# A change to a kernel

A Trainium2 kernel in raw Bass. Each change is traced through the code before it is run; then its result is given, and at the end why.

## The inputs

From the reference program:

~~~python
kernel_name = 'mk_gnn_preln_d4_gnn_r64_c431f0'
~~~

The reference program's inputs, by name, type and shape:

~~~text
x: float32 [50000, 128]
src: int32 [25000]
dst: int32 [25000]
edge_attr_128: float32 [25000, 128]
L0_gnn_W1: float32 [128, 128]
L0_gnn_b1: float32 [128]
L0_gnn_W2: float32 [128, 128]
L0_gnn_b2: float32 [128]
L0_gnn_gamma: float32 [128]
L0_gnn_beta: float32 [128]
L1_gnn_Wl1: float32 [128, 512]
L1_gnn_Wr1: float32 [128, 512]
L1_gnn_att1: float32 [4, 128]
L1_gnn_b1: float32 [128]
L1_gnn_g1: float32 [128]
L1_gnn_be1: float32 [128]
L1_gnn_Wl2: float32 [128, 512]
L1_gnn_Wr2: float32 [128, 512]
L1_gnn_att2: float32 [4, 128]
L1_gnn_b2: float32 [128]
L1_gnn_g2: float32 [128]
L1_gnn_be2: float32 [128]
L2_gnn_W_n: float32 [4, 128, 64]
L2_gnn_a_src: float32 [4, 64]
L2_gnn_a_dst: float32 [4, 64]
L2_gnn_mlp_W1: float32 [256, 256]
L2_gnn_mlp_b1: float32 [256]
L2_gnn_mlp_W2: float32 [256, 128]
L2_gnn_mlp_b2: float32 [128]
~~~

## The kernel

This version passes the check below. Parts that the changes do not touch are left out, as marked.

~~~python
import numpy as np
from contextlib import ExitStack
import concourse.bass as bass
from concourse import mybir
F32 = mybir.dt.float32
I32 = mybir.dt.int32
ALU = mybir.AluOpType
ACT = mybir.ActivationFunctionType
AX = mybir.AxisListType
P = 128
D = 128
H = 4
SUB = 4
TILE = P * SUB
K = 7
# ... lines 16 to 28 left out
class Phase:
    def __init__(self, nc, name):
        self.nc, self.name, self.stack, self.used = nc, name, ExitStack(), []
# ... lines 32 to 34 left out
    def __exit__(self, *error):
        if error[0] is None:
# ... lines 37 to 44 left out
    def ps(self, name, shape, dt=F32):
        return self.stack.enter_context(self.nc.psum_tensor(self.name + name, shape, dt))
# ... lines 47 to 50 left out
    def sbs(self, name, shape, dt=F32, n=K):
        return [self.sb(f"{name}{k}", shape, dt) for k in range(n)]
# ... lines 53 to 63 left out
    nt, flat = g.NTE, g.EP // P
    with Phase(nc, "prepare_indices_") as m:
        idx = g.idx
        nxt = m.sb("nxt", [P, nt, SUB], I32)
        dstf, nxtf, same, lastf = (m.sb(n, [P, nt, SUB]) for n in ("dstf", "nxtf", "same", "lastf"))
        rowi = m.sb("rowi", [P, 3, flat], I32)
        rowf = m.sb("rowf", [P, 3, flat])
        keep = m.sb("keep", [P, 2, flat])
        loaded, loaded_rows, steps = m.sem("loaded"), m.sem("loaded_rows"), m.sem("steps")
        idx_made, keep_made, stored = m.sem("idx_made"), m.sem("keep_made"), m.sem("stored")
        with nc.Block() as block:
            @block.sync
            def _(sp):
                tiles = lambda x: x.rearrange("t p s -> p t s")
                with nc.allow_non_contiguous_dma("four indices a run"):
                    sp.dma_start(idx[:, :, 0:4], tiles(g.src_t)).then_inc(loaded, 16)
                    sp.dma_start(idx[:, :, 4:8], tiles(g.dst_t)).then_inc(loaded, 16)
                    sp.dma_start(nxt[:, :, :], tiles(g.nxt_t)).then_inc(loaded, 16)
                for j, row in enumerate((g.dst_r, g.prev_r, g.next_r)):
                    sp.dma_start(rowi[:, j, :], row.rearrange("o (p j) -> (o p) j", p=P)).then_inc(loaded_rows, 16)
                sp.wait_ge(keep_made, 1)
                sp.dma_start(g.KEEP.rearrange("o (p j) -> (o p) j", p=P), keep[:, 0, :]).then_inc(stored, 16)
                sp.dma_start(g.KEEPN.rearrange("o (p j) -> (o p) j", p=P), keep[:, 1, :]).then_inc(stored, 16)
                sp.wait_ge(idx_made, 1)
                sp.dma_start(g.IDX.rearrange("t p s -> p t s"), idx[:, :, :]).then_inc(stored, 16)
                sp.wait_ge(stored, 3 * 16)
            @block.vector
            def _(dve):
                count = [0]
                def step(instruction):
                    count[0] += 1
                    instruction.then_inc(steps, 1)
                    dve.wait_ge(steps, count[0])
                dve.wait_ge(loaded_rows, 3 * 16)
                step(dve.tensor_copy(rowf[:, :, :], rowi[:, :, :]))
                dve.tensor_tensor(keep[:, 0, :], rowf[:, 0, :], rowf[:, 1, :], ALU.is_equal)
                dve.tensor_tensor(keep[:, 1, :], rowf[:, 0, :], rowf[:, 2, :], ALU.is_equal).then_inc(keep_made, 1)
                dve.wait_ge(loaded, 3 * 16)
                dve.tensor_copy(dstf[:, :, :], idx[:, :, 4:8])
                dve.memset(idx[:, :, 12:16], 0)
                step(dve.tensor_copy(nxtf[:, :, :], nxt[:, :, :]))
                step(dve.tensor_tensor(same[:, :, :], dstf[:, :, :], nxtf[:, :, :], ALU.is_equal))
                step(dve.scalar_tensor_tensor(out=lastf[:, :, :], in0=same[:, :, :], scalar=float(g.NP), in1=dstf[:, :, :],
                                              op0=ALU.mult, op1=ALU.add))
                dve.tensor_copy(idx[:, :, 8:12], lastf[:, :, :]).then_inc(idx_made, 1)
def wait_alone(eng, sem, value, own):
    eng.wait_ge(sem, value)
    eng.sem_inc(own, 1)
def gather(pool, out, table, index):
    return pool.indirect_dma_start(out=out, out_offset=None, in_=table,
                                   in_offset=bass.IndirectOffsetOnAxis(ap=index, axis=0))
def scatter_last(pool, table, index, rows, bound):
    return pool.indirect_dma_start(out=table, out_offset=bass.IndirectOffsetOnAxis(ap=index, axis=0),
                                   in_=rows, in_offset=None, bounds_check=bound, oob_is_err=False)
def make_identity(pool, ident, made, cleared):
    pool.memset(ident[:, :], 0.0).then_inc(cleared, 1)
    pool.wait_ge(cleared, 1)
# ... lines 121 to 128 stand in the diff
        self.std_done, self.rstd_done, self.shift_done = (m.sem(f"{name}_{n}") for n in ("std_done", "rstd_done", "shift_done"))
    def take_stats(self, dve, x, k):
        for a in range(SUB):
            last = dve.bn_stats(out=self.stats[k][:, a, :], in_=x[:, a, :])
        last.then_inc(self.stats_done, 1)
    def moments(self, dve, k, done):
        dve.wait_ge(self.stats_done, done)
        dve.sem_inc(self.own, 1)
        for a in range(SUB):
            last = dve.bn_aggr(out=self.mv[k][:, a, :], in_=self.stats[k][:, a, :])
        last.then_inc(self.mv_done, 1)
    def root(self, act, k, done, eps):
        act.wait_ge(self.mv_done, done)
        act.activation(self.std[k][:, :], self.mv[k][:, :, 1], ACT.Sqrt, bias=eps[:, :]).then_inc(self.std_done, 1)
    def scales(self, dve, k, done):
        self.invert(dve, k, done)
        self.shifts(dve, k, done)
    def invert(self, dve, k, done):
        dve.wait_ge(self.std_done, done)
        dve.reciprocal(self.rstd[k][:, :], self.std[k][:, :]).then_inc(self.rstd_done, 1)
    def shifts(self, dve, k, done):
        dve.wait_ge(self.rstd_done, done)
        dve.scalar_tensor_tensor(out=self.shift[k][:, :], in0=self.mv[k][:, :, 0], scalar=-1.0, in1=self.rstd[k][:, :],
                                 op0=ALU.mult, op1=ALU.mult).then_inc(self.shift_done, 1)
    def apply(self, act, out, x, k, func):
        for a in range(SUB):
            last = act.activation(out[:, a, :], x[:, a, :], func,
                                  bias=self.shift[k][:, a:a + 1], scale=self.rstd[k][:, a:a + 1])
        return last
def past(eng, sem, value):
    if not isinstance(value, int) or value > 0:
        eng.wait_ge(sem, value)
def pipeline(eng, bodies, tiles, steps):
    def at(t, i, first):
        for lag, step in steps:
            k = t - lag
            if 0 <= k < tiles:
                step(k, i)
            elif k < 0 and not first:
                step(tiles + k, i - 1)
    for t in range(tiles):
        at(t, 0, True)
    if bodies > 1:
        with eng.Fori(1, bodies) as i:
            for t in range(tiles):
                at(t, i, False)
    for t in range(tiles, tiles + max(lag for lag, _ in steps)):
        at(t, bodies - 1, True)
def slot(k):
    return 2 if k == K - 1 else k % 2
def slot_before(k, i):
    earlier = [j for j in range(k) if slot(j) == slot(k)]
    if earlier:
        return earlier[-1], i
    return max(j for j in range(K) if slot(j) == slot(k)), i - 1
def rows_freed(eng, scattered, start, k, i):
    kb, ib = slot_before(k, i)
    if not isinstance(ib, int) or ib >= 0:
        eng.wait_ge(scattered[kb], (ib + 1) * 64 + start)
def slot_uses(k, i):
    return i if slot(k) == 2 else i * (K // 2) + k // 2
def slot_tiles(slot):
    return (K + 1 - slot) // 2
def run_bodies(eng, nb, body):
    with eng.Fori(0, nb) as i:
        body(i)
def turns(k, i):
    return i * (NB // RING) + k // RING
def node_stream(sp, nb, load, freed, store, lag):
    def load_next(k, i):
        if k < NB - RING or not isinstance(i, int) or i < nb - 1:
            freed(k, i)
            load((k + RING) % NB, i + (k + RING) // NB)
    for k in range(RING):
        load(k, 0)
    for t in range(NB):
        load_next(t, 0)
        if t >= lag:
            store(t - lag, 0)
    if nb > 2:
        with sp.Fori(1, nb - 1) as i:
            for t in range(NB):
                load_next(t, i)
# ... lines 212 to 216 left out
def gine_edges(nc, g):
    nb = g.NTE // K
    fills = g.NP // (TILE * K)
    with Phase(nc, "gine_edges_") as m:
        ident, eps, zero = m.sb("ident", [P, P]), m.sb("eps", [P, 1]), m.sb("zero", [P, K * TILE])
        idx = m.sbs("idx", [P, 16], I32)
        hs, ea, msg = m.sbs("hs", [P, SUB, D]), m.sbs("ea", [P, SUB, D]), m.sbs("msg", [P, SUB, D])
        keep, msgT, sumT, rows = (m.sbs(n, [P, TILE]) for n in ("keep", "msgT", "sumT", "rows"))
        turned = [m.ps(f"turned{j}", [P, TILE]) for j in range(2)]
        back = [m.ps(f"back{j}", [P, TILE]) for j in range(2)]
        norm = Norm(m, "norm")
# ... lines 228 to 234 left out
        with nc.Block() as block:
# ... lines 236 to 279 left out
            def _(dve):
# ... lines 281 to 284 left out
                def moments(k, i):
                    dve.wait_ge(hs_in[k], i * 64 + (64 + hs0))
                    norm.take_stats(dve, hs[k], k)
                    norm.moments(dve, k, i * K + k + 1)
                def scan(k, i):
                    n = i * K + k
                    dve.wait_ge(msgT_made, n + 1)
                    past(dve, scanned, n)
                    dve.tensor_tensor_scan(sumT[k][:, :], keep[k][:, :], msgT[k][:, :],
                                           sumT[k - 1][:, TILE - 1:TILE], ALU.mult, ALU.add).then_inc(scanned, 1)
                def add(k, i):
                    norm.scales(dve, k, i * K + k + 1)
                    dve.wait_ge(h_made, i * K + k + 1)
                    dve.wait_ge(tile_in[k], (i + 1) * 32)
                    dve.tensor_tensor(msg[k][:, :, :], hs[k][:, :, :], ea[k][:, :, :], ALU.add).then_inc(msg_made, 1)
                pipeline(dve, nb, K, [(0, moments), (1, scan), (0, add)])
            @block.tensor
            def _(pe):
                pe.wait_ge(ident_made, 1)
                def turn(k, i):
                    n = i * K + k
                    pe.wait_ge(msg_made, n + 1)
                    past(pe, msgT_made, n - 1 if k else n)
                    for s in range(SUB):
                        last = pe.transpose(turned[k % 2][:, s * P:(s + 1) * P], msg[k][:, s, :], ident[:, :])
                    last.then_inc(msgT_psum, 1)
                def turn_back(k, i):
                    n = i * K + k
                    pe.wait_ge(scanned, n + 1)
                    past(pe, rows_made, n - 1 if k else n)
                    for s in range(SUB):
                        last = pe.transpose(back[k % 2][:, s * P:(s + 1) * P], sumT[k][:, s * P:(s + 1) * P], ident[:, :])
                    last.then_inc(back_psum, 1)
                pipeline(pe, nb, K, [(1, turn_back), (0, turn)])
            @block.scalar
            def _(act):
                act.wait_ge(eps_set, 1)
                def normalize(k, i):
                    act.wait_ge(norm.shift_done, i * K + k + 1)
                    norm.apply(act, hs[k], hs[k], k, ACT.Relu).then_inc(h_made, 1)
                def copy_turned(k, i):
                    act.wait_ge(msgT_psum, i * K + k + 1)
                    act.activation(msgT[k][:, :], turned[k % 2][:, :], ACT.Relu).then_inc(msgT_made, 1)
                def copy_back(k, i):
                    act.wait_ge(back_psum, i * K + k + 1)
                    past(act, agg_out[k], i * 64 + agg0)
                    act.activation(rows[k][:, :], back[k % 2][:, :], ACT.Copy).then_inc(rows_made, 1)
                pipeline(act, nb, K, [
                    (0, lambda k, i: norm.root(act, k, i * K + k + 1, eps)),
                    (1, copy_back), (0, normalize), (0, copy_turned)])
def gine_mlp(nc, g):
    nb = g.NTN // NB
    rows_each = g.NP // P
    flat = lambda t: t[:, :, :].rearrange("p a d -> p (a d)")
    with Phase(nc, "gine_mlp_") as m:
        ident = m.sb("ident", [P, P])
        w1, w2, b1, b2 = m.sb("w1", [D, D]), m.sb("w2", [D, D]), m.sb("b1", [D, 1]), m.sb("b2", [D, 1])
        gamma, beta, eps = m.sb("gamma", [D, 1]), m.sb("beta", [D, 1]), m.sb("eps", [P, 1])
        x, agg, h, s = (m.sbs(n, [P, SUB, D]) for n in ("x", "agg", "h", "s"))
        sT, hidT, yT = m.sbs("sT", [P, TILE]), m.sbs("hidT", [P, TILE]), m.sbs("yT", [P, TILE])
        y_stats, y_mv, y_std = m.sb("y_stats", [P, g.NTN, 6]), m.sb("y_mv", [P, 2]), m.sb("y_std", [P, 1])
# ... lines 346 to 352 stand in the diff
            m.sem(n) for n in ("h_made", "s_made", "turned_done", "sT_made", "hid_done", "hidT_made", "y_done", "yT_made", "y_measured"))
        own, steps, y_root, mv_ready = m.sem("own"), m.sem("steps"), m.sem("y_root"), m.sem("mv_ready")
        with nc.Block() as block:
            @block.sync
            def _(sp):
                def load(k, i):
                    r, n = k % RING, i * NB + k
                    sp.dma_start(x[r][:, :, :], node_rows(g.x, n)).then_inc(tile_in[r], 16)
                    sp.dma_start(agg[r][:, :, :], node_rows(g.AGG, n)).then_inc(tile_in[r], 16)
                    if k == 0 and isinstance(i, int) and i == 0:
                        for dst, src in ((w1, g.w1T), (w2, g.w2T), (b1, g.b1), (b2, g.b2), (gamma, g.gamma), (beta, g.beta)):
                            sp.dma_start(dst[:, :], src).then_inc(weights_in, 16)
                    if k == 6 and isinstance(i, int) and i == 0:
                        sp.wait_ge(self_made, 1)
                        sp.dma_start(g.POS.rearrange("(p j) w -> p j w", p=P), self_row[:, :, :]).then_inc(self_out, 16)
                def freed(k, i):
                    sp.wait_ge(s_made, i * NB + k + 1)
                def store(k, i):
                    r, n = k % RING, i * NB + k
                    sp.wait_ge(yT_made, n + 1)
                    sp.dma_start(g.YT[bass.ds(n, 1), :, :].rearrange("t p j -> (t p) j"), yT[r][:, :]).then_inc(y_out[r], 16)
                node_stream(sp, nb, load, freed, store, 5)
                for r in range(RING):
                    sp.wait_ge(y_out[r], 16 * turns(r, nb))
            @block.gpsimd
            def _(pool):
                make_identity(pool, ident, ident_made, cleared)
                def add(k, i):
                    r, n = k % RING, i * NB + k
                    past(pool, turned_done, n + 1 - RING)
                    pool.wait_ge(h_made, n + 1)
                    pool.tensor_tensor(flat(s[r]), flat(h[r]), flat(agg[r]), ALU.add).then_inc(s_made, 1)
                pool.iota(self_row[:, :, :], pattern=[[1, rows_each], [0, 16]], base=0, channel_multiplier=rows_each).then_inc(self_made, 1)
                pool.iota(edge_row[:, :, :, :], pattern=[[TILE, g.NTE], [1, 2], [0, 16]], base=g.NP, channel_multiplier=SUB).then_inc(edge_made, 1)
                for n in range(g.NTN):
                    add(n % NB, n // NB)
                    if n == 0:
                        pool.wait_ge(edge_made, 1)
                        wait_alone(pool, self_out, 16, steps_own)
                    e, c = n // 2, n % 2
                    scatter_last(pool, g.POS[:, :], g.idx[:, e, 8 + c:9 + c], edge_row[:, e, c, :], g.NP - 1).then_inc(g.placed, 16)
                pool.wait_ge(g.placed, 16 * g.NTN)
            @block.vector
            def _(dve):
                dve.memset(eps[:, :], EPS).then_inc(eps_set, 1)
                dve.wait_ge(weights_in, 6 * 16)
                def take_stats(k, i):
                    r = k % RING
                    dve.wait_ge(tile_in[r], 32 * (turns(k, i) + 1))
                    norm.take_stats(dve, x[r], r)
                def copy_y(k, i):
                    r, n = k % RING, i * NB + k
                    dve.wait_ge(y_done, n + 1)
                    past(dve, y_out[r], 16 * turns(k, i))
                    dve.tensor_scalar(yT[r][:, :], y[k % 2][:, :], b2[:, :], None, ALU.add).then_inc(yT_made, 1)
                def measure_y(k, i):
                    n = i * NB + k
                    dve.wait_ge(yT_made, n + 1)
                    dve.bn_stats(out=y_stats[:, bass.ds(n, 1), :].rearrange("p t c -> p (t c)"), in_=yT[k % RING][:, :]).then_inc(y_measured, 1)
                pipeline(dve, nb, NB, [
                    (0, take_stats),
                    (9, copy_y),
                    (1, lambda k, i: norm.moments(dve, k % RING, i * NB + k + 1)),
                    (3, lambda k, i: norm.scales(dve, k % RING, i * NB + k + 1)),
# ... lines 417 to 429 left out
                dve.reciprocal(y_std[:, :], y_std[:, :]).then_inc(steps, 1)
                dve.wait_ge(steps, 1)
                dve.tensor_tensor(g.bn_scale[:, :], y_std[:, :], gamma[:, :], ALU.mult).then_inc(steps, 1)
                dve.wait_ge(steps, 2)
                dve.tensor_tensor(g.bn_shift[:, :], y_mv[:, 0:1], g.bn_scale[:, :], ALU.mult).then_inc(steps, 1)
                dve.wait_ge(steps, 3)
                dve.tensor_tensor(g.bn_shift[:, :], beta[:, :], g.bn_shift[:, :], ALU.subtract)
            @block.tensor
            def _(pe):
                pe.wait_ge(ident_made, 1)
                pe.wait_ge(weights_in, 6 * 16)
                def turn(k, i):
                    r, n = k % RING, i * NB + k
                    pe.wait_ge(s_made, n + 1)
                    past(pe, sT_made, n - 1)
                    for a in range(SUB):
                        last = pe.transpose(turned[k % 2][:, a * P:(a + 1) * P], s[r][:, a, :], ident[:, :])
                    last.then_inc(turned_done, 1)
                def first(k, i):
                    n = i * NB + k
                    pe.wait_ge(sT_made, n + 1)
                    past(pe, hidT_made, n - 1)
                    pe.matmul(hid[k % 2][:, :], w1[:, :], sT[k % RING][:, :], start=True, stop=True).then_inc(hid_done, 1)
                def second(k, i):
                    n = i * NB + k
                    pe.wait_ge(hidT_made, n + 1)
                    past(pe, yT_made, n - 1)
                    pe.matmul(y[k % 2][:, :], w2[:, :], hidT[k % RING][:, :], start=True, stop=True).then_inc(y_done, 1)
                pipeline(pe, nb, NB, [(0, turn), (1, first), (2, second)])
            @block.scalar
            def _(act):
                act.wait_ge(eps_set, 1)
                act.wait_ge(weights_in, 6 * 16)
                def normalize(k, i):
                    r, n = k % RING, i * NB + k
                    act.wait_ge(norm.shift_done, n + 1)
                    past(act, s_made, n + 1 - RING)
                    norm.apply(act, h[r], x[r], r, ACT.Relu).then_inc(h_made, 1)
                def copy_turned(k, i):
                    n = i * NB + k
                    act.wait_ge(turned_done, n + 1)
                    past(act, hid_done, n + 1 - RING)
                    act.activation(sT[k % RING][:, :], turned[k % 2][:, :], ACT.Copy).then_inc(sT_made, 1)
                def hidden(k, i):
                    n = i * NB + k
                    act.wait_ge(hid_done, n + 1)
                    past(act, y_done, n + 1 - RING)
                    act.activation(hidT[k % RING][:, :], hid[k % 2][:, :], ACT.Relu, bias=b1[:, :]).then_inc(hidT_made, 1)
                pipeline(act, nb, NB, [
                    (0, lambda k, i: norm.root(act, k % RING, i * NB + k + 1, eps)),
                    (2, normalize), (4, copy_turned), (6, hidden)])
                act.wait_ge(mv_ready, 1)
                act.activation(y_std[:, :], y_mv[:, 1:2], ACT.Sqrt, bias=eps[:, :]).then_inc(y_root, 1)
def gine_finish(nc, g):
    nb = g.NTN // NB
    with Phase(nc, "gine_finish_") as m:
        ident, eps = m.sb("ident", [P, P]), m.sb("eps", [P, 1])
        x, yT, bT = m.sbs("x", [P, SUB, D]), m.sbs("yT", [P, TILE]), m.sbs("bT", [P, TILE])
        x1, h1, x1_beta = (m.sbs(n, [P, SUB, D]) for n in ("x1", "h1", "x1_beta"))
# ... lines 489 to 495 stand in the diff
        with nc.Block() as block:
            @block.sync
            def _(sp):
                for a in range(SUB):
                    broadcast_rows(sp, beta[:, a, :], g.conv_norms[1][2], beta_in)
                def load(k, i):
                    r, n = k % RING, i * NB + k
                    sp.dma_start(x[r][:, :, :], node_rows(g.x, n)).then_inc(tile_in[r], 16)
                    sp.dma_start(yT[r][:, :], g.YT[bass.ds(n, 1), :, :].rearrange("t p j -> (t p) j")).then_inc(tile_in[r], 16)
                def freed(k, i):
                    sp.wait_ge(x1_made, i * NB + k + 1)
                def store(k, i):
                    r, n = k % RING, i * NB + k
                    sp.wait_ge(h1_made, n + 1)
                    sp.wait_ge(shifted_made, n + 1)
                    sp.dma_start(node_rows(g.X, n), x1_beta[r][:, :, :]).then_inc(out[r], 16)
                    sp.dma_start(node_rows(g.H, n), h1[r][:, :, :]).then_inc(out[r], 16)
                node_stream(sp, nb, load, freed, store, 4)
                for r in range(RING):
                    sp.wait_ge(out[r], 32 * turns(r, nb))
            @block.gpsimd
            def _(pool):
                make_identity(pool, ident, ident_made, cleared)
                pool.wait_ge(beta_in, 16 * SUB)
                def add_beta(k, i):
                    r, n = k % RING, i * NB + k
                    wait_alone(pool, x1_made, n + 1, own)
                    past(pool, out[r], 32 * turns(k, i))
                    pool.tensor_tensor(x1_beta[r][:, :, :], x1[r][:, :, :], beta[:, :, :], ALU.add).then_inc(shifted_made, 1)
                pool.iota(edge_row[:, :, :, :], pattern=[[TILE, g.NTE], [1, 2], [0, 16]], base=g.NP + 2, channel_multiplier=SUB).then_inc(edge_made, 1)
                for n in range(g.NTN):
                    add_beta(n % NB, n // NB)
                    if n == 0:
                        wait_alone(pool, edge_made, 1, own)
                    e, s = n // 2, n % 2
                    scatter_last(pool, g.POS[:, :], g.idx[:, e, 10 + s:11 + s], edge_row[:, e, s, :], g.NP - 1).then_inc(g.placed, 16)
                pool.wait_ge(g.placed, 32 * g.NTN)
            @block.tensor
            def _(pe):
                pe.wait_ge(ident_made, 1)
                def turn(k, i):
                    r, n = k % RING, i * NB + k
                    pe.wait_ge(bT_made, n + 1)
                    past(pe, x1_made, n + 1 - RING)
                    for a in range(SUB):
                        last = pe.transpose(rows[r][:, a, :], bT[r][:, a * P:(a + 1) * P], ident[:, :])
                    last.then_inc(rows_done, 1)
                pipeline(pe, nb, NB, [(0, turn)])
            @block.vector
            def _(dve):
                dve.memset(eps[:, :], EPS).then_inc(eps_set, 1)
                def add(k, i):
                    r = k % RING
                    dve.wait_ge(rows_done, i * NB + k + 1)
                    past(dve, out[r], 32 * turns(k, i))
                    dve.tensor_tensor(x1[r][:, :, :], rows[r][:, :, :], x[r][:, :, :], ALU.add).then_inc(x1_made, 1)
                def take_stats(k, i):
                    dve.wait_ge(x1_made, i * NB + k + 1)
                    norm.take_stats(dve, x1[k % RING], k % RING)
                pipeline(dve, nb, NB, [
                    (0, add),
                    (1, lambda k, i: norm.moments(dve, k % RING, i * NB + k + 1)),
                    (3, lambda k, i: norm.scales(dve, k % RING, i * NB + k + 1)),
                    (0, take_stats)])
            @block.scalar
            def _(act):
# ... lines 562 to 567 left out
                def normalize(k, i):
                    r = k % RING
                    act.wait_ge(norm.shift_done, i * NB + k + 1)
                    past(act, out[r], 32 * turns(k, i))
                    norm.apply(act, h1[r], x1[r], r, ACT.Relu).then_inc(h1_made, 1)
                pipeline(act, nb, NB, [
                    (0, batch_norm),
                    (3, lambda k, i: norm.root(act, k % RING, i * NB + k + 1, eps)),
                    (5, normalize)])
def conv_logits(nc, g, layer):
    nb = g.NTE // K
    with Phase(nc, f"conv_logits{layer}_") as m:
        ident, wr, att = m.sb("ident", [P, P]), m.sb("wr", [D, H * D]), m.sb("att", [D, H, 32])
        mean = m.sb("mean", [D, H])
        idx = m.sbs("idx", [P, 16], I32)
        hs, hd, hdT = m.sbs("hs", [P, SUB, D]), m.sbs("hd", [P, SUB, D]), m.sbs("hdT", [P, TILE], n=3)
        sloped, leaky = m.sbs("sloped", [P, TILE], n=2 * H), m.sbs("leaky", [P, TILE], n=2 * H)
        logit = [m.sbs(f"logit{j}_", [P, TILE], n=3) for j in range(2)]
        hsT_ps, hdT_ps = m.ps("hsT_ps", [P, TILE]), m.ps("hdT_ps", [P, TILE])
        z = [m.ps(f"z{h}", [P, TILE]) for h in range(H)]
        dots = [m.ps(f"dots{j}", [P, TILE]) for j in range(2)]
# ... lines 589 to 733 left out
def edge_softmax(nc, g, layer, self_loops, share):
    J = g.EP // CH
    with Phase(nc, f"edge_softmax{layer}_") as m:
# ... lines 737 to 744 left out
        row, col = m.ps("row", [1, P]), m.ps("col", [P, 1])
# ... lines 746 to 750 left out
        with nc.Block() as block:
# ... lines 752 to 766 left out
            def _(dve):
# ... lines 768 to 820 left out
                step(dve.reciprocal(total[:, :], total[:, :]))
# ... lines 822 to 847 left out
def conv_aggregate(nc, g, layer):
    nb = g.NTE // K
    with Phase(nc, f"conv_aggregate{layer}_") as m:
        ident = m.sb("ident", [P, P])
        idx = m.sbs("idx", [P, 16], I32)
        alphaT, keep = m.sbs("alphaT", [H, TILE]), m.sbs("keep", [P, TILE])
        alpha, diff = m.sbs("alpha", [P, SUB * H], n=3), m.sbs("diff", [P, TILE], n=3)
        part, sumT, rows = m.sbs("part", [P, SUB, D], n=3), m.sbs("sumT", [P, TILE], n=3), m.sbs("rows", [P, TILE])
        y = [m.ps(f"y{s}", [P, H * D]) for s in range(SUB)]
        alpha_ps, partT, back = m.ps("alpha_ps", [P, SUB * H]), m.ps("partT", [P, TILE]), m.ps("back", [P, TILE])
# ... lines 858 to 931 left out
                    past(act, y_done, SUB * (n - 1))
                    act.activation(diff[slot(k)][:, :], g.diffT[:, bass.ds(n * TILE, TILE)], ACT.Copy).then_inc(diff_copied, 1)
                def copy_rows(k, i):
                    act.wait_ge(back_done, i * K + k + 1)
                    past(act, agg_out[k], i * 64 + agg0)
                    act.activation(rows[k][:, :], back[:, :], ACT.Copy).then_inc(rows_made, 1)
                pipeline(act, nb, K, [(0, copy_alpha), (0, copy_diff), (4, copy_rows)])
            @block.vector
            def _(dve):
                for j in range(3):
                    dve.memset(sumT[j][:, TILE - 1:TILE], 0.0).then_inc(tail_set, 1)
                dve.wait_ge(tail_set, 3)
                def weigh(k, i):
                    n = i * K + k
                    dve.wait_ge(alpha_made, n + 1)
                    past(dve, partT_done, n - 1)
                    for pair in range(2):
                        for h in range(H):
                            if h:
                                dve.wait_ge(part_step, (H - 1) * (2 * n + pair) + h)
                            for s in (2 * pair, 2 * pair + 1):
                                if h == 0:
                                    dve.wait_ge(y_done, SUB * n + s + 1)
                                a = alpha[slot(k)][:, s * H + h:s * H + h + 1]
                                yh, out = y[s][:, h * D:(h + 1) * D], part[slot(k)][:, s, :]
                                if h == 0:
                                    last = dve.tensor_scalar(out, yh, a, None, ALU.mult)
                                else:
                                    last = dve.scalar_tensor_tensor(out=out, in0=yh, scalar=a, in1=out, op0=ALU.mult, op1=ALU.add)
                            last.then_inc(part_made if h == H - 1 else part_step, 1)
                def scan(k, i):
                    n = i * K + k
                    dve.wait_ge(partT_done, n + 1)
                    past(dve, scanned, n)
                    past(dve, back_done, n - 1)
                    before = sumT[slot(k - 1 if k else K - 1)]
                    dve.tensor_tensor_scan(sumT[slot(k)][:, :], keep[k][:, :], partT[:, :], before[:, TILE - 1:TILE],
                                           ALU.mult, ALU.add).then_inc(scanned, 1)
                pipeline(dve, nb, K, [(3, scan), (1, weigh)])
def conv_nodes(nc, g, layer, final):
    nb = g.NTN // NB
    bias_in, gamma_in, beta_in = g.conv_norms[layer]
    flat = lambda t: t[:, :, :].rearrange("p a d -> p (a d)")
    at = lambda step: lambda n: step(n % NB, n // NB)
    with Phase(nc, f"conv_nodes{layer}_") as m:
        ident, eps = m.sb("ident", [P, P]), m.sb("eps", [P, 1])
        gamma, beta = m.sb("gamma", [P, D]), None if final else m.sb("beta", [P, TILE])
        bias, bias_mean, ones = m.sb("bias", [1, TILE]), m.sb("bias_mean", [1, 1]), m.sb("ones", [1, P])
        h, agg = m.sbs("h", [P, SUB, D]), m.sbs("agg", [P, SUB, D])
        x = m.sbs("x", [P, SUB, D]) if final else None
        hT = m.sbs("hT", [P, TILE], n=2)
        base, scaled, res = (m.sbs(n, [P, SUB, D]) for n in ("base", "scaled", "res"))
        squares = m.sbs("squares", [P, SUB, D])
        power, std, rstd = (m.sbs(n, [P, SUB]) for n in ("power", "std", "rstd"))
        h_out = m.sbs("h_out", [P, SUB, D]) if final else res
        x_out, b2 = (m.sbs("x_out", [P, SUB, D]), m.sb("b2", [P, TILE])) if final else (None, None)
        pos = None if final else m.sb("pos", [P, g.NTE, 2, 16], I32)
# ... lines 989 to 995 stand in the diff
        squared, std_made, rstd_made = (m.sem(n) for n in ("squared", "std_made", "rstd_made"))
        scaled_made, sum_made, all_made = (m.sem(n) for n in ("scaled_made", "sum_made", "all_made"))
        own = m.sem("own")
        n_in, n_out = (48, 32) if final else (32, 16)
        n_weights = 1 + 2 * SUB
        with nc.Block() as block:
            @block.sync
            def _(sp):
                broadcast_rows(sp, gamma[:, :], gamma_in, weights_in)
                for a in range(SUB):
                    if not final:
                        broadcast_rows(sp, beta[:, a * D:(a + 1) * D], beta_in, weights_in)
                    else:
                        broadcast_rows(sp, b2[:, a * D:(a + 1) * D], g.mb2, weights_in)
                    sp.dma_start(bias[:, a * D:(a + 1) * D], bias_in).then_inc(weights_in, 16)
                def load(k, i):
                    r, n = k % RING, i * NB + k
                    sp.dma_start(h[r][:, :, :], node_rows(g.H, n)).then_inc(tile_in[r], 16)
                    sp.dma_start(agg[r][:, :, :], node_rows(g.AGG, n)).then_inc(tile_in[r], 16)
                    if final:
                        sp.dma_start(x[r][:, :, :], node_rows(g.X, n)).then_inc(tile_in[r], 16)
                def freed(k, i):
                    sp.wait_ge(base_made, i * NB + k + 1)
                    sp.wait_ge(o_done, i * NB + k + 1)
                def store(k, i):
                    r, n = k % RING, i * NB + k
                    sp.wait_ge(all_made, n + 1)
                    sp.dma_start(node_rows(g.H, n), h_out[r][:, :, :]).then_inc(out[r], 16)
                    if final:
                        sp.wait_ge(x_made, n + 1)
                        sp.dma_start(node_rows(g.X, n), x_out[r][:, :, :]).then_inc(out[r], 16)
                node_stream(sp, nb, load, freed, store, 8 if final else 5)
                for r in range(RING):
                    sp.wait_ge(out[r], n_out * turns(r, nb))
            @block.gpsimd
            def _(pool):
                make_identity(pool, ident, ident_made, cleared)
                pool.wait_ge(weights_in, 16 * n_weights)
                def make_base(k, i):
                    r, n = k % RING, i * NB + k
                    past(pool, sum_made, n + 1 - RING)
                    wait_alone(pool, tile_in[r], n_in * (turns(k, i) + 1), own)
                    pool.tensor_tensor(flat(base[r]), flat(h[r]), flat(x[r]) if final else beta[:, :], ALU.add).then_inc(base_made, 1)
                def add_base(k, i):
                    r, n = k % RING, i * NB + k
                    pool.wait_ge(scaled_made, n + 1)
                    pool.wait_ge(base_made, n + 1)
                    past(pool, all_made, n + 1 - RING)
                    past(pool, x_made, n + 1 - RING)
                    pool.tensor_tensor(flat(res[r]), flat(scaled[r]), flat(base[r]), ALU.add).then_inc(sum_made, 1)
                def add_bias(k, i):
                    r, n = k % RING, i * NB + k
                    pool.wait_ge(sum_made, n + 1)
                    past(pool, out[r], n_out * turns(k, i))
                    pool.tensor_tensor(flat(x_out[r]), flat(res[r]), b2[:, :], ALU.add).then_inc(x_made, 1)
                if final:
                    sweep(g.NTN, [(lag, at(step)) for lag, step in [(0, make_base), (3, add_base), (4, add_bias)]])
# ... lines 1053 to 1084 left out
            def _(dve):
# ... lines 1086 to 1098 left out
                def invert(k, i):
                    dve.wait_ge(std_made, i * NB + k + 1)
                    dve.reciprocal(rstd[k % RING][:, :], std[k % RING][:, :]).then_inc(rstd_made, 1)
                def scale(k, i):
                    r, n = k % RING, i * NB + k
                    dve.wait_ge(rstd_made, n + 1)
                    past(dve, sum_made if final else all_made, n + 1 - RING)
                    for a in range(SUB):
                        last = dve.scalar_tensor_tensor(out=scaled[r][:, a, :], in0=o_ps[n % 4][:, a, :], scalar=rstd[r][:, a:a + 1],
# ... lines 1108 to 1114 left out
                def last_stats(k, i):
                    dve.wait_ge(sum_made, i * NB + k + 1)
                    last_norm.take_stats(dve, res[k % RING], k % RING)
                steps = [(0, copy_turned), (2, invert), (2, scale)]
                if final:
                    steps += [
                        (4, last_stats),
                        (4, lambda k, i: last_norm.moments(dve, k % RING, i * NB + k + 1)),
                        (5, lambda k, i: last_norm.invert(dve, k % RING, i * NB + k + 1)),
                        (5, lambda k, i: last_norm.shifts(dve, k % RING, i * NB + k + 1))]
# ... lines 1125 to 1128 left out
            def _(act):
# ... lines 1130 to 1137 left out
                def root(k, i):
# ... lines 1139 to 1141 left out
                    act.activation(std[r][:, :], power[r][:, :], ACT.Sqrt, bias=eps[:, :], scale=1.0 / D).then_inc(std_made, 1)
# ... lines 1143 to 1147 left out
                def last_normalize(k, i):
                    r, n = k % RING, i * NB + k
                    act.wait_ge(last_norm.shift_done, n + 1)
                    past(act, out[r], n_out * turns(k, i))
                    last_norm.apply(act, h_out[r], res[r], r, ACT.Relu).then_inc(all_made, 1)
                steps = [(1, square), (1, root)]
                if final:
                    steps += [
                        (5, lambda k, i: last_norm.root(act, k % RING, i * NB + k + 1, eps)),
# ... lines 1157 to 1168 left out
def gat_logits(nc, g):
    N, M = g.NTE, g.NTN
    flat = lambda t: t[:, :, :].rearrange("p a d -> p (a d)")
    with Phase(nc, "gat_logits_") as m:
# ... lines 1173 to 1175 left out
        hs, hd, hdT = m.sbs("hs", [P, SUB, D]), m.sbs("hd", [P, SUB, D]), m.sbs("hdT", [P, TILE], n=2)
        sloped, logit = m.sbs("sloped", [H, TILE], n=2), m.sbs("logit", [H, TILE], n=2)
        x, x3, h4, total = (m.sbs(n, [P, SUB, D], n=4) for n in ("x", "x3", "h4", "total"))
        hsT_ps, hdT_ps = ([m.ps(f"{n}{j}", [P, TILE]) for j in range(2)] for n in ("hsT_ps", "hdT_ps"))
        e_ps, c_ps = [m.ps(f"e_ps{j}", [H, TILE]) for j in range(2)], m.ps("c_ps", [P, D])
        norm = Norm(m, "norm")
# ... lines 1182 to 1189 left out
        with nc.Block() as block:
# ... lines 1191 to 1252 left out
            def _(act):
# ... lines 1254 to 1262 left out
                def normalize(d):
                    act.wait_ge(norm.shift_done, d + 1)
                    past(act, h4_out[d % 4], 16 * (d // 4))
                    past(act, total_made, d - 3)
                    norm.apply(act, h4[d % 4], x3[d % 4], d % 7, ACT.Relu).then_inc(h4_made, 1)
                for t in range(M + 5):
                    if t % 2 == 0:
                        lane(t // 2, N, [(0, copy_dst), (1, slope)])
                    lane(t, M, [(1, lambda d: norm.root(act, d % 7, d + 1, eps)), (3, normalize)])
            @block.vector
            def _(dve):
# ... lines 1274 to 1300 left out
                def take_stats(d):
                    dve.wait_ge(x3_made, d + 1)
                    norm.take_stats(dve, x3[d % 4], d % 7)
# ... lines 1304 to 1307 left out
                dense = [(4, add_h4), (0, add), (1, lambda d: norm.moments(dve, d % 7, d + 1)), (0, take_stats),
                         (2, lambda d: norm.scales(dve, d % 7, d + 1))]
# ... lines 1310 to 1313 left out
def gat_aggregate(nc, g):
    N = g.NTE
    flat = lambda t: t[:, :, :].rearrange("p a d -> p (a d)")
    with Phase(nc, "gat_aggregate_") as m:
        ident, eps = m.sb("ident", [P, P]), m.sb("eps", [P, 1])
        w1, w2, b1 = m.sb("w1", [P, 2, HID]), m.sb("w2", [P, 2, D]), m.sb("b1", [P, 2])
        alphaT, keep = m.sbs("alphaT", [H, TILE], n=4), m.sbs("keep", [P, TILE], n=4)
        alpha, part, sumT = m.sbs("alpha", [P, SUB * H], n=3), m.sbs("part", [P, SUB, HID], n=2), m.sbs("sumT", [P, 2, TILE], n=3)
        headsT, hidT = m.sbs("headsT", [P, 2, TILE], n=2), m.sbs("hidT", [P, 2, TILE], n=2)
        xd, x3, h4, base = m.sbs("xd", [P, SUB, D], n=7), m.sbs("x3", [P, SUB, D], n=4), m.sbs("h4", [P, SUB, D], n=4), m.sbs("base", [P, SUB, D], n=3)
        pos = m.sb("pos", [P, N, SUB // 2, 16], I32)
        y = [m.ps(f"y{j}", [P, 2, HID]) for j in range(2)]
        partT, hid = ([m.ps(f"{n}{j}", [P, TILE]) for j in range(2)] for n in ("partT", "hid"))
        o, alpha_ps = m.ps("o", [P, SUB, D]), m.ps("alpha_ps", [P, SUB * H])
        norm = Norm(m, "norm")
# ... lines 1329 to 1336 left out
        with nc.Block() as block:
# ... lines 1338 to 1410 left out
            def _(act):
# ... lines 1412 to 1426 left out
                def normalize(n):
                    act.wait_ge(norm.shift_done, n + 1)
                    past(act, h4_out[n % 4], 16 * (n // 4))
                    past(act, base_made, n - 3)
                    norm.apply(act, h4[n % 4], x3[n % 4], n % 7, ACT.Relu).then_inc(h4_made, 1)
                sweep(N, [(0, copy_alpha), (2, relu_heads), (3, hidden), (5, lambda n: norm.root(act, n % 7, n + 1, eps)), (6, normalize)])
            @block.vector
            def _(dve):
# ... lines 1435 to 1459 left out
                def take_stats(n):
                    dve.wait_ge(x3_made, n + 1)
                    norm.take_stats(dve, x3[n % 4], n % 7)
# ... lines 1463 to 1466 left out
                sweep(N, [(2, scan), (1, weigh), (5, lambda n: norm.moments(dve, n % 7, n + 1)), (4, add), (7, add_h4),
                          (5, lambda n: norm.scales(dve, n % 7, n + 1)), (4, take_stats)])
def mean_edges(nc, g):
    N = g.NTE
    table, col = g.H4, 12
    with Phase(nc, "mean_edges_") as m:
        hs, sumT, rows = m.sbs("hs", [P, SUB, D], n=7), m.sbs("sumT", [P, TILE], n=3), m.sbs("rows", [P, SUB, D], n=7)
        keep, base = m.sbs("keep", [P, TILE], n=4), m.sbs("base", [P, SUB, D], n=6)
        two, counts, half = m.sb("two", [1, TILE]), m.sbs("counts", [1, TILE], n=2), m.sbs("half", [P, SUB], n=2)
        turned, back, counts_ps = ([m.ps(f"{n}{j}", [P, TILE]) for j in range(2)] for n in ("turned", "back", "counts_ps"))
# ... lines 1477 to 1482 left out
        with nc.Block() as block:
# ... lines 1484 to 1527 left out
            def _(dve):
# ... lines 1529 to 1542 left out
                def finish(n):
                    dve.wait_ge(counted, n + 1)
                    dve.reciprocal(half[n % 2][:, :], counts_ps[n % 2][:, 0:SUB]).then_inc(half_made, 1)
# ... lines 1546 to 1556 left out
        before = self.counted.get(id(sems), 0)
# ... lines 1558 to 1623 left out
    before, after = np.append(np.int32(-1), dst[:-1]), np.append(dst[1:], np.int32(-1))
# ... lines 1625 to 1655 left out
~~~

## The check

Each version is built for the chip and then run in the instruction-level simulator with its race detector on. The run must end, and the outputs must be finite and agree with the reference within bounds. A version can fail by a data race, a semaphore race, a deadlock, NaN or inf, wrong values, a read of memory that it has not written, or a refusal by the build. The simulator fills memory that was never written with NaN and refuses most reads of bytes that still belong to an earlier tile. The race detector takes semaphore waits and drains, with what follows from them, as order. Queue order serves between TensorE's matmuls and transposes, except in the row-tile case below; on another engine it does not order a compute instruction's write after an earlier compute instruction's read, whatever the distance. It also counts as data races, when nothing orders them, two engines on one PSUM bank and 32-partition quadrant, reads included; two matmuls from different row tiles of one tiling mode into one bank and quadrant; and two Pool instructions in which different Q7 cores both read or both write the same 16 partitions, the cores being counted from each operand's start partition. A wait on an engine's compute instruction covers its earlier compute instructions. Most reads of SBUF or PSUM bytes last written under another tensor's name are refused, padding included.

## Change 1, to the kernel above

~~~diff
--- before.py
+++ after.py
@@ -121,8 +121,13 @@
     pool.affine_select(out=ident[:, :], in_=ident[:, :], compare_op=ALU.not_equal, fill=1.0, base=0,
                        pattern=[[-1, P]], channel_multiplier=1).then_inc(made, 1)
 class Norm:
-    def __init__(self, m, name):
-        self.stats, self.mv = m.sbs(f"{name}_stats", [P, SUB, 6]), m.sbs(f"{name}_mv", [P, SUB, 2])
+    def __init__(self, m, name, apart=False):
+        self.stats = m.sbs(f"{name}_stats", [P, SUB, 6])
+        if apart:
+            mv = m.ps(f"{name}_mv", [P, K, SUB, 2])
+            self.mv = [mv[:, k, :, :] for k in range(K)]
+        else:
+            self.mv = m.sbs(f"{name}_mv", [P, SUB, 2])
         self.std, self.rstd = m.sbs(f"{name}_std", [P, SUB]), m.sbs(f"{name}_rstd", [P, SUB])
         self.shift = m.sbs(f"{name}_shift", [P, SUB])
         self.stats_done, self.own, self.mv_done = (m.sem(f"{name}_{n}") for n in ("stats_done", "own", "mv_done"))
@@ -346,7 +351,7 @@
         turned, hid, y = ([m.ps(f"{n}{j}", [P, TILE]) for j in range(2)] for n in ("turned", "hid", "y"))
         self_row, edge_row = m.sb("self_row", [P, rows_each, 16], I32), m.sb("edge_row", [P, g.NTE, 2, 16], I32)
         self_made, edge_made, self_out, steps_own = (m.sem(n) for n in ("self_made", "edge_made", "self_out", "steps_own"))
-        norm = Norm(m, "norm")
+        norm = Norm(m, "norm", apart=True)
         tile_in, y_out = m.sems("tile_in"), m.sems("y_out")
         cleared, ident_made, weights_in, eps_set = (m.sem(n) for n in ("cleared", "ident_made", "weights_in", "eps_set"))
         h_made, s_made, turned_done, sT_made, hid_done, hidT_made, y_done, yT_made, y_measured = (
@@ -489,7 +494,7 @@
         beta, beta_in, shifted_made, own = m.sb("beta", [P, SUB, D]), m.sem("beta_in"), m.sem("shifted_made"), m.sem("own")
         rows = [m.ps(f"rows{j}", [P, SUB, D]) for j in range(RING)]
         edge_row, edge_made = m.sb("edge_row", [P, g.NTE, 2, 16], I32), m.sem("edge_made")
-        norm = Norm(m, "norm")
+        norm = Norm(m, "norm", apart=True)
         tile_in, out = m.sems("tile_in"), m.sems("out")
         cleared, ident_made, eps_set = (m.sem(n) for n in ("cleared", "ident_made", "eps_set"))
         bT_made, rows_done, x1_made, h1_made = (m.sem(n) for n in ("bT_made", "rows_done", "x1_made", "h1_made"))
@@ -989,7 +994,7 @@
         x_made, pos_copied = m.sem("x_made"), m.sem("pos_copied")
         turned = [m.ps(f"turned{j}", [P, TILE]) for j in range(2)]
         o_ps = [m.ps(f"o_ps{j}", [P, SUB, D]) for j in range(4)]
-        last_norm = Norm(m, "last_norm") if final else None
+        last_norm = Norm(m, "last_norm", apart=True) if final else None
         tile_in, out = m.sems("tile_in"), m.sems("out")
         cleared, ident_made, set_once, weights_in, bias_step = (m.sem(n) for n in ("cleared", "ident_made", "set_once", "weights_in", "bias_step"))
         turned_done, hT_made, o_done, base_made = (m.sem(n) for n in ("turned_done", "hT_made", "o_done", "base_made"))
~~~

### Trace

1. The diff, hunk by hunk.
- Hunk 1: `Norm` gains `apart`. With it, `mv` is one PSUM tensor `[P, K, SUB, 2]` fp32 and `self.mv[k]` is the slice `mv[:, k, :, :]`. Without it, `mv` stays seven SBUF tensors. No semaphore changes.
- Hunk 2: `gine_mlp` uses `apart=True`, beside six PSUM tensors (`turned`, `hid`, `y`, two each).
- Hunk 3: `gine_finish` uses `apart=True`, beside `RING` PSUM tensors `rows`.
- Hunk 4: the final `conv_nodes` uses `apart=True` for `last_norm`, beside two `turned` and four `o_ps`.

2. Layout. Per partition the tensor holds 7 × 4 × 2 × 4 = 224 bytes, and slot k starts at byte 32k. All seven slots fit in one 2 KiB bank. Every access covers 128 partitions, so all four quadrants.

3. PSUM space. In `gine_mlp`, six tensors of `[P, 512]` fp32 take 12288 bytes. Adding 224 gives 12512 of 16384, and seven banks of eight if the new tensor is rounded up to a bank. The final `conv_nodes` has 2 + 4 = 6 full banks in the printed lines, so the same sum holds. In `gine_finish` there are `RING` banks. The line that sets `RING` is left out, but `x[r]` with `r = k % RING` indexes lists of `n=K` entries, so `RING` is at most 7. At worst that is 14336 + 224 = 14560 bytes, or eight banks exactly. The printed allocations fit.

4. Operand legality.
- `bn_aggr(out=self.mv[k][:, a, :], ...)` is a VectorE write of fp32 at byte 32k + 8a. The Trainium skill, "PSUM — Partial Sum Buffer", allows VectorE writes of 4-byte types.
- `root` reads `self.mv[k][:, :, 1]` on ScalarE at byte 32k + 4, step 2, which is element-aligned.
- `shifts` has `in0=self.mv[k][:, :, 0]` in PSUM and `in1=self.rstd[k]` in SBUF. That is one PSUM tensor input, the most the same page permits.
- No printed Pool, DMA or TensorE line names `mv`.
Each new operand suits its engine.

5. First writer. `root` waits `act.wait_ge(self.mv_done, done)`, and `moments` increments `mv_done` on the last of four `bn_aggr`, which fill all 8 floats of slot k under the name `norm_mv`. `shifts` follows `rstd_done`, which follows `std_done`, which follows `root`. Every read comes after the write of its slot, so no unwritten bytes are read.

6. The new question. VectorE writes and reads `mv`, and ScalarE reads it. Before the change each slot was a separate SBUF tensor, so only accesses to the same slot needed order. Now every VectorE access to any slot must be ordered against every ScalarE access to any slot, because the check counts two engines on one bank and quadrant, reads included. The PSUM page agrees that a different address in the same bank and quadrant still collides.

7. `gine_mlp`, VectorE stream, first body (i = 0). Tile n is index `i * NB + k`.
- t=0: `take_stats(0)`.
- t=1: `take_stats(1)`, `moments(0)`; `mv_done` reaches 1.
- t=2: `take_stats(2)`, `moments(1)`; this waits `stats_done >= 2`, writes slot 1, and `mv_done` reaches 2.
- t=3: `take_stats(3)`, `moments(2)` writes slot 2, then `scales(0)` waits `std_done >= 1`.
`copy_y` at lag 9 does not run yet. Lines 417 to 429, which end the step list, are left out; the printed `measure_y` waits only on `yT_made`.

8. ScalarE stream: t=0 `root(0)` waits `mv_done >= 1`, reads slot 0 and brings `std_done` to 1. t=1 `root(1)` waits `mv_done >= 2`. t=2 `root(2)`, then `normalize(0)` waits `shift_done >= 1`.

9. Is `root(0)` ordered against `moments(1)`? For `root(0)` to come first, VectorE would need a wait that depends on `std_done >= 1` before t=2. Its waits up to there are `weights_in`, `tile_in[0..2]` and `stats_done`. The first `RING` loads are issued by `for k in range(RING): load(k, 0)` ahead of any `freed`, and the loads of tiles 0 to 2 precede the `self_made` wait at k == 6. None of these depends on ScalarE. For `moments(1)` to come first, ScalarE would need `mv_done >= 2` before `root(0)`, but it waits for 1. Neither order exists. `root(0)` reads bytes 4 to 31 of the bank while `bn_aggr` may write bytes 32 to 63 of it. `moments(2)` is unordered against `root(0)` and `root(1)` too, since the first `std_done` wait stands behind it at t=3.

10. Middle and last trips. At t=5 VectorE runs `moments(4)` and then `scales(2)`. Its latest `std_done` wait before `moments(4)` is `>= 2`, from `scales(1)` at t=4. That covers `root(0)` and `root(1)`, and leaves `root(2)` and `root(3)` free to overlap the write of slot 4. `shifts(2)` reads slot 2 after `std_done >= 3`, while `root(3)` may be reading slot 3, a read against a read from two engines. For the last tile, `moments(NTN-1)` is unordered against `root(NTN-2)` in the same way. The conflict recurs on every trip.

11. Does the semaphore arithmetic move? No wait, increment or lag is altered, so the counts of `stats_done`, `mv_done`, `std_done`, `rstd_done` and `shift_done` are those of the passing version, and no new cycle of waits can form. Reuse of one slot after `RING` tiles keeps its old order: `moments(n + RING)` at t = n + RING + 1 stands behind the `std_done >= n + 1` wait at t = n + 3 for `RING` above 2.

12. `gine_finish`. VectorE runs `moments(0)` at t=1, `moments(1)` at t=2, `moments(2)` at t=3 and then `scales(0)`. ScalarE runs `root(0)` at its t=3, after `batch_norm(3)`. VectorE at t=2 has waited on `rows_done >= 3`, which depends on `bT_made >= 3`; `batch_norm` is left out, but it sits at lag 0, so tile 2 is at ScalarE's t=2, before `root(0)`. `root(0)` itself waits for `mv_done >= 1` only. The printed lines give no order between `root(0)` and `moments(1)`.

13. Final `conv_nodes`. `moments(n)` is at lag 4 and `invert`, `shifts` at lag 5. At t=5 VectorE runs `moments(1)` before `invert(0)` waits `std_done >= 1` of `last_norm`. ScalarE's `last_norm.root(0)` waits `mv_done >= 1`. Part of the ScalarE steps is left out, so this phase is only a likely repeat of the same pair.

14. Weighing. Space fits in the printed allocations, the operands are legal and every read has its writer. The missing order of step 9 is a property of the waits and holds on every schedule. It is met in `gine_mlp`, the first changed phase in the file, at tile 1, and `gine_finish` repeats it. A refusal by the build would come earlier, but no printed line gives grounds for one. The expected outcome is a PSUM bank conflict between ScalarE's `root(0)` read and VectorE's `bn_aggr` write of slot 1, reported as a data race.

Verdict before the run: it fails with a data race (chance of passing: 4 in 100).

### Result

The version failed with a data race.

~~~text
PsumBankConflict: PSUM bank conflict (core 0): DVE WRITE(gine_mlp_norm_mv) and the earlier Activation READ(gine_mlp_norm_mv) both use PSUM bank 6, partitions 0-31, and nothing orders them: the earlier instruction is Activation instruction #344 and engine DVE is only synchronized with Activation instructions through #343.
Prior Instruction I-3670 : ACT Activation wait:S[gine_mlp_norm_mv_done]>=1 out=[dt.float32@gine_mlp_norm_std0_set:[[4, 128], [1, 4]]] in=[dt.float32@gine_mlp_norm_mv_set+1:[[56, 128], [2, 4]], dt.float32@gine_mlp_eps_set:[[1, 128], [1, 1]], 1, 0] func=ActivationFunctionType.Sqrt  update:S[gine_mlp_norm_std_done]++1
Current Instruction I-2573 : DVE BNStatsAggregate out=[dt.float32@gine_mlp_norm_mv_set+8:[[56, 128], [1, 2]]] in=[dt.float32@gine_mlp_norm_stats1_set:[[24, 128], [1, 6]]] 
~~~

## Trying a fix

Step 9 found this: I-3670, the wait on `norm_mv_done` >= 1, is `root(0)` reading slot 0; I-2573 is `moments(1)` writing at element 8, slot 1. Running `scales(n - 1)` before `moments(n)` supplies the order; steps 12 and 13 name the other phases needing it.

~~~diff
--- before.py
+++ after.py
@@ -418,6 +418,6 @@
                     (0, take_stats),
                     (9, copy_y),
+                    (2, lambda k, i: norm.scales(dve, k % RING, i * NB + k + 1)),
                     (1, lambda k, i: norm.moments(dve, k % RING, i * NB + k + 1)),
-                    (3, lambda k, i: norm.scales(dve, k % RING, i * NB + k + 1)),
                     (9, measure_y)])
                 dve.wait_ge(y_measured, g.NTN)
@@ -560,6 +560,6 @@
                 pipeline(dve, nb, NB, [
                     (0, add),
+                    (2, lambda k, i: norm.scales(dve, k % RING, i * NB + k + 1)),
                     (1, lambda k, i: norm.moments(dve, k % RING, i * NB + k + 1)),
-                    (3, lambda k, i: norm.scales(dve, k % RING, i * NB + k + 1)),
                     (0, take_stats)])
             @block.scalar
@@ -1125,7 +1125,7 @@
                     steps += [
                         (4, last_stats),
-                        (4, lambda k, i: last_norm.moments(dve, k % RING, i * NB + k + 1)),
                         (5, lambda k, i: last_norm.invert(dve, k % RING, i * NB + k + 1)),
-                        (5, lambda k, i: last_norm.shifts(dve, k % RING, i * NB + k + 1))]
+                        (5, lambda k, i: last_norm.shifts(dve, k % RING, i * NB + k + 1)),
+                        (4, lambda k, i: last_norm.moments(dve, k % RING, i * NB + k + 1))]
                 else:
                     steps += [(3, finish)]
~~~

Each `moments(n)` now follows the `std_done` wait for `root(n - 1)`, and `root(n)` waits on `mv_done`, which covers `shifts(n - 1)`. Both engines therefore alternate on the bank. Counts and PSUM space stay the same. The new risk is a deadlock: in `gine_finish`, `scales(t - 2)` needs `root(t - 2)` behind `batch_norm(t + 1)`, which likely needs only loads and older rows. Left-out steps keep a small doubt. Chance of passing: 89 in 100.

The patched version passed the check.

The pass confirms that the reordered steps order every access to `mv` that the check met and bring no deadlock; it was not run on a chip. No run tested a hunk alone, and for the final `conv_nodes` step 13 had called the conflict "only a likely repeat". The patch cures the fault, with `mv` kept in PSUM. It gives up the overlap of `root(n - 1)` with `moments(n)`. No other printed `Norm` sets `apart`.

## Why change 1 failed

The deciding rule stands in the check and in the Trainium skill, "PSUM — Partial Sum Buffer": two engines may not use one bank and 32-partition quadrant at once, even at disjoint columns. These lines were safe in the passing kernel because each slot was its own SBUF tensor.

On a chip the result would suffer when the accesses overlap: that page reports `PSUM_COLLISION` and mostly wrong data for the colliding reads, while a write that collided only with a read landed intact.

The trace in hindsight. Step 9 decided it. The result settles the doubt of steps 3 and 14: the build accepted all three phases. It also shows that the omitted end of VectorE's step list, noted in step 7, adds no order between this pair. Step 9 took `RING` to be at least 3; the printed lines of `gine_mlp` bear that out, since Pool waits for `self_out` after `add(0)`, and with `RING` of 5 or less the load with `k == 6` would first wait for a second `s_made`. Steps 12 and 13 rested on left-out ScalarE lines. Those two repeats were not run to a report, since the check stopped first; the patched version puts the scales before the moments in both and passed.

To carry over. When a ring of small SBUF slots shared by two engines moves into one PSUM bank, check the waits between different slots as well: every access by one engine to that bank and quadrant, reads included, must be ordered against every access by the other.
